# A change to a kernel

A Trainium2 kernel in raw Bass. Each change is traced through the code before it is run; then its result is given, and at the end why.

## The inputs

From the reference program:

~~~python
kernel_name = 'mk_adj_resnorm_d2_adj_r2_885b19'
~~~

The reference program's inputs, by name, type and shape:

~~~text
x: float32 [16, 512, 128]
adj: float32 [16, 512, 512]
L0_gnn_w_se: float32 [3, 128]
L0_gnn_b_se: float32 [3]
L0_gnn_conv1_w: float32 [128, 128, 1]
L0_gnn_bn1_g: float32 [128]
L0_gnn_bn1_b: float32 [128]
L0_gnn_bn1_m: float32 [128]
L0_gnn_bn1_v: float32 [128]
L0_gnn_conv2_w: float32 [128, 128, 17]
L0_gnn_bn2_g: float32 [128]
L0_gnn_bn2_b: float32 [128]
L0_gnn_bn2_m: float32 [128]
L0_gnn_bn2_v: float32 [128]
L0_gnn_w_msg: float32 [128, 128]
L0_gnn_b_msg: float32 [128]
L0_gnn_w_ih: float32 [384, 256]
L0_gnn_b_ih: float32 [384]
L0_gnn_w_hh: float32 [384, 128]
L0_gnn_b_hh: float32 [384]
L1_gnn_W1: float32 [5, 128, 256]
L1_gnn_b1: float32 [5, 256]
L1_gnn_W2: float32 [5, 256, 128]
L1_gnn_b2: float32 [5, 128]
L1_gnn_fusion_w: float32 [5]
~~~

## The kernel

This version passes the check below. Parts that the changes do not touch are left out, as marked.

~~~python
import numpy as np
import concourse.bass as bass
from concourse import mybir
from contextlib import ExitStack
B, N, D = 16, 512, 128
TAPS = 17
PAD = (TAPS - 1) // 2
EPS = 1e-5
GROUPS = [list(range(25)), [0, 1, 2, 3, 4, 5, 6, 7, 8], [0, 9, 10, 11, 12, 13, 14],
          [6, 7, 8, 12, 13, 14], [3, 4, 5, 9, 10, 11]]
HID = 256
GN = 25
SLOT = 32
PAIRS = B // 2
GSIZE = [2 * len(g) for g in GROUPS]
GOFF = [sum(GSIZE[:g]) for g in range(len(GROUPS))]
CC = sum(GSIZE)
NG = len(GROUPS)
CH = N // D
HALF = N // 2
G3 = (TAPS + 1) // 3
PH = HALF + PAD
KD = 24
# ... lines 24 to 39 left out
NV = 14
C_SEL = 0
C_SELT = C_SEL + CC
C_SAME = C_SELT + 64
C_G5 = C_SAME + CC
C_G5T = C_G5 + NG
C_ID = C_G5T + CC
C_ROW = C_ID + D
C_ONE = C_ROW + 3
C_MH = C_ONE + 1
NCONST = C_MH + 8
# ... lines 51 to 68 left out
def gnn_kernel(nc, xT, adjT, consts, vecs, w_rows, b_rows, w_c1, w_c2, w_ih, w_hh, w_msg, b_msg,
# ... lines 70 to 72 left out
    ALU = mybir.AluOpType
    ACT = mybir.ActivationFunctionType
    AX = mybir.AxisListType
    ctx = ExitStack()
    with ctx:
        def sb(name, shape, dt=fp32):
            return ctx.enter_context(nc.sbuf_tensor(name, shape, dt))
        def sem(name):
            return ctx.enter_context(nc.semaphore(name))
        def full(ap):
            return ap.bitcast(fp32)
        cst = sb("cst", [128, NCONST])
# ... lines 85 to 104 left out
        x_h = [sb(f"x_h{p}", [128, N], fp32r) for p in range(2)]
        x_l = [sb(f"x_l{p}", [128, N], fp32r) for p in range(2)]
        adj = [sb(f"adj{p}", [128, CH, N]) for p in range(2)]
        uab = sb("uab", [64, 2 * N]); u = uab[:, 0:N]; ab = uab[:, N:2 * N]; val = sb("val", [64, N]); val_h = sb("val_h", [64, N], fp32r)
        left = sb("left", [KD, N], fp32r); right = sb("right", [KD, N], fp32r)
        h1 = sb("h1", [128, 2 * PH + 2])
        dd = sb("dd", [128, 2, PH]); dd_h = sb("dd_h", [128, 2, PH], fp32r); dd_l = sb("dd_l", [128, 2, PH], fp32r)
        sd = sb("sd", [128, 2, 2, PH]); sd_h = sb("sd_h", [128, 2, 2, PH], fp32r); sd_l = sb("sd_l", [128, 2, 2, PH], fp32r)
        am = sb("am", [128, CH, N])
        am_h = sb("am_h", [128, CH, N], fp32r); am_l = sb("am_l", [128, CH, N], fp32r)
        mt = sb("mt", [128, N])
        m_h = [sb(f"m_h{p}", [128, N], fp32r) for p in range(2)]
        m_l = [sb(f"m_l{p}", [128, N], fp32r) for p in range(2)]
        n_h = sb("n_h", [128, N], fp32r); n_l = sb("n_l", [128, N], fp32r)
        mid = sb("mid", [128, 2, HALF]); cu = sb("cu", [128, N]); cv = sb("cv", [128, N])
        c_h = sb("c_h", [128, N], fp32r); c_l = sb("c_l", [128, N], fp32r)
        rt = sb("rt", [128, N]); r1 = rt; zt = sb("zt", [128, N])
        gg = sb("gg", [128, N]); tt = sb("tt", [128, N]); nn = sb("nn", [128, N])
        yn = sb("yn", [128, CH, D]); st = sb("st", [128, CH, 6]); mv = sb("mv", [128, CH, 2]); base = sb("base", [128, CH + 1]); rs = sb("rs", [128, CH + 1])
        yo = [sb(f"yo{p}", [128, CH, D]) for p in range(2)]
        x1 = sb("x1", [64, PAIRS, D])
        bd = sb("bd", [64, PAIRS, 64])
# ... lines 127 to 131 left out
        ring = [ctx.enter_context(nc.psum_tensor(f"ring{i}", [128, N], fp32)) for i in range(2)]
        p_outer = ctx.enter_context(nc.psum_tensor("p_outer", [128, N], fp32))
        p_middle = ctx.enter_context(nc.psum_tensor("p_middle", [128, N], fp32))
        p_r, p_z, p_gi, p_gh = [ctx.enter_context(nc.psum_tensor(n, [128, N], fp32)) for n in ("p_r", "p_z", "p_gi", "p_gh")]
# ... lines 136 to 141 left out
        s_deg = sem("s_deg"); s_dg = sem("s_dg"); s_dpow = sem("s_dpow"); s_dinv = sem("s_dinv")
        s_fw = sem("s_fw"); s_fe = sem("s_fe"); s_wcol = sem("s_wcol")
        s_x = [sem(f"s_x{p}") for p in range(2)]
        s_adj = [sem(f"s_adj{p}") for p in range(2)]
        s_xh = sem("s_xh"); s_xl = sem("s_xl"); s_xk = sem("s_xk")
        s_rows = sem("s_rows"); s_u0 = sem("s_u0"); s_u = sem("s_u"); s_ab = sem("s_ab"); s_val = sem("s_val"); s_valh = sem("s_valh")
        s_left = sem("s_left"); s_right = sem("s_right")
        s_c1 = sem("s_c1"); s_h1 = sem("s_h1"); s_dd = sem("s_dd"); s_ddh = sem("s_ddh"); s_ddl = sem("s_ddl")
        s_sd = sem("s_sd"); s_sdh = sem("s_sdh"); s_sdl = sem("s_sdl")
        s_msg = sem("s_msg"); s_mt = sem("s_mt"); s_mh = sem("s_mh"); s_ml = sem("s_ml")
        s_d = [sem(f"s_d{c}") for c in range(CH)]; s_e = [sem(f"s_e{c}") for c in range(CH)]
        s_am = [sem(f"s_am{c}") for c in range(CH)]; s_amh = sem("s_amh"); s_aml = sem("s_aml")
        s_outer = sem("s_outer"); s_middle = sem("s_middle"); s_mid = sem("s_mid"); s_mids = sem("s_mids"); s_cu = sem("s_cu"); s_cv = sem("s_cv"); s_ch = sem("s_ch"); s_cl = sem("s_cl")
        s_nmp = sem("s_nmp"); s_nh = sem("s_nh"); s_nl = sem("s_nl")
        s_gx = sem("s_gx"); s_gn = sem("s_gn"); s_gr = sem("s_gr"); s_gi = sem("s_gi"); s_gz = sem("s_gz")
        s_rt = sem("s_rt"); s_zt = sem("s_zt"); s_r1 = sem("s_r1"); s_gg = sem("s_gg"); s_tt = sem("s_tt"); s_nn = sem("s_nn")
        s_ya = sem("s_ya"); s_yb = sem("s_yb"); s_y2 = sem("s_y2")
        s_t = sem("s_t"); s_yn = sem("s_yn"); s_st = sem("s_st"); s_mv = sem("s_mv"); s_base = sem("s_base"); s_rs = sem("s_rs"); s_grow = sem("s_grow"); s_yo = sem("s_yo")
        s_out = [sem(f"s_out{p}") for p in range(2)]
        s_spread = sem("s_spread"); s_columns = sem("s_columns"); s_combined = sem("s_combined"); s_msel = sem("s_msel")
        s_gathered = sem("s_gathered"); s_agT = sem("s_agT"); s_first = sem("s_first"); s_hid0 = sem("s_hid0"); s_hid1 = sem("s_hid1")
# ... lines 163 to 165 left out
        HP = 4
        LOTS = [(0, 4), (4, PAIRS - 1), (PAIRS - 1, PAIRS)]
        EARLY, LATE = (0, 1), (2,)
        def part(t, a, rows, width):
            flat = t[:] if len(t.shape) == 2 else t[:].rearrange("p a b -> p (a b)")
            return flat[0:rows, a:a + PAIRS * width].rearrange("p (j w) -> p j w", w=width)
# ... lines 172 to 183 left out
        BC_BANKS, MSEL_BANKS = (p_r, p_z), (p_gi, p_gh)
        TR_BANKS = (p_r, p_z, p_z)
# ... lines 186 to 189 left out
        TS_BANKS = (p_outer, p_middle)
        AGG2_BANKS = (ring[1], p_gh, p_r)
        SC_BANKS = (p_outer, p_middle, ring[0])
        def lot(i):
            return slice(*LOTS[i])
        def lot_size(i):
            return LOTS[i][1] - LOTS[i][0]
        def pairs(h):
            return slice(HP * h, HP * h + HP)
        def group(g):
            return slice(GOFF[g], GOFF[g] + GSIZE[g])
        def banked(bank_, rows, width, count=HP):
            return bank_[0:rows, 0:count * width].rearrange("p (j w) -> p j w", w=width)
        def cols(bank_, g):
            return bank_[:, 0:(PAIRS - 1) * GSIZE[g]].rearrange("p (j w) -> p j w", w=GSIZE[g])
        ERL = slice(0, PAIRS - 1)
        class GroupsPE:
            def spread(self, pe, mm):
                pe.wait_ge(s_diag, 2)
                for h in range(2):
                    mm(BC_BANKS[h][0:CC, 0:HP * CC], cst[0:CC, C_SAME:C_SAME + CC], diag[:, pairs(h), :]).then_inc(s_spread, 1)
            def combine(self, pe, mm):
                for h in range(2):
                    pe.wait_ge(s_columns, h + 1)
                    mm(MSEL_BANKS[h][0:64, 0:HP * CC], cst[0:CC, C_SELT:C_SELT + 64], ac[0:CC, pairs(h), :]).then_inc(s_combined, 1)
            def aggregate(self, pe, mm, i):
                for n, j in enumerate(range(*LOTS[i])):
                    last = mm(TR_BANKS[i][:, CC * n:CC * n + CC], x1[:, j, :], msel[:, j, :])
                last.then_inc(s_gathered, 1)
            def first_early(self, pe, mm, groups):
                for g in groups:
                    for k in range(2):
                        if g == 2:
                            pe.wait_ge((s_rt, s_zt)[k], B)
                        if g >= 3:
                            pe.wait_ge((s_hid0, s_hid1)[k], g - 2)
                        if (g, k) == (1, 1):
                            pe.wait_ge(s_gg, B)
                        mm(cols(W1_BANKS[(2 * g + k) % 6], g), gw1[:, g, D * k:D * k + D],
                           agT[:, ERL, group(g)]).then_inc(s_first, 1)
            def second_early(self, pe, mm, groups):
                for g in groups:
                    pe.wait_ge(s_hid0, g + 1); pe.wait_ge(s_hid1, g + 1)
                    if g in (1, 2):
                        pe.wait_ge((s_hid0, s_hid1)[g - 1], 3)
                    if g >= 3:
                        pe.wait_ge(s_sT, g - 2)
                    for k in range(2):
                        last = mm(cols(W2_BANKS[g % 3], g), gw2[:, g, k, :], hT[k][:, ERL, group(g)], k == 0, k == 1)
                    last.then_inc(s_second, 1)
            def first_late(self, pe, mm):
                pe.wait_ge(s_agT, 3)
                for k in range(2):
                    for g in range(NG):
                        last = mm(W1_LATE[k][:, group(g)], gw1[:, g, D * k:D * k + D], agT[:, PAIRS - 1, group(g)])
                    last.then_inc(s_first, 1)
            def second_late(self, pe, mm):
                for k in range(2):
                    pe.wait_ge((s_hid0, s_hid1)[k], NG + 1)
                    for g in range(NG):
                        last = mm(W2_LATE[0:CC, 0:D], hz[:, k, g, :], gw2[:, g, k, :], g == 0 and k == 0, g == NG - 1 and k == 1)
                last.then_inc(s_second, 1)
            def back(self, pe, mm, i):
                for n, j in enumerate(range(*LOTS[i])):
                    last = nc.tensor.transpose(TS_BANKS[i][0:CC, D * n:D * n + D], sT[:, j, :], cst[:, C_ID:C_ID + D])
                last.then_inc(s_back, 1)
            def aggregate2(self, pe, mm, i):
                pe.wait_ge(s_bias, 32)
                pe.wait_ge(s_ss, i + 1)
                for n, j in enumerate(range(*LOTS[i])):
                    last = mm(AGG2_BANKS[i][0:CC, D * n:D * n + D], ac[:, j, :], ss[:, j, :])
                last.then_inc(s_agg2, 1)
            def residual(self, pe, mm, i):
                mm(SC_BANKS[i][0:64, 0:D * lot_size(i)], cst[0:64, C_ID:C_ID + 64], x1[:, lot(i), :], True, False)
            def scatter(self, pe, mm, i):
                pe.wait_ge(s_o2, i + 1)
                first = i in EARLY
                mm(SC_BANKS[i][0:64, 0:D * lot_size(i)], cst[0:CC, C_SELT:C_SELT + 64], o2[:, lot(i), :], first, True).then_inc(s_scattered, 1)
        class GroupsAct:
            def combined(self, act):
                for h in range(2):
                    act.wait_ge(s_combined, h + 1)
                    nc.scalar.activation(msel[:, pairs(h), :], banked(MSEL_BANKS[h], 64, CC), ACT.Copy).then_inc(s_msel, 1)
            def channels(self, act, i):
                act.wait_ge(s_gathered, i + 1)
                nc.scalar.activation(agT[:, lot(i), :], banked(TR_BANKS[i], 128, CC, lot_size(i)), ACT.Copy).then_inc(s_agT, 1)
            def hidden(self, act, g):
                act.wait_ge(s_first, 2 * g + 1)
                nc.scalar.activation(hT0[:, ERL, group(g)], cols(W1_BANKS[(2 * g) % 6], g), ACT.Relu,
                                     bias=gb1[:, g, 0:1]).then_inc(s_hid0, 1)
            def hidden_late(self, act):
                act.wait_ge(s_hz, 1)
                act.wait_ge(s_first, 2 * NG + 1)
                for g in range(NG):
                    last = nc.scalar.activation(hz[:, 0, g, group(g)], W1_LATE[0][:, group(g)], ACT.Relu, bias=gb1[:, g, 0:1])
                last.then_inc(s_hid0, 1)
            def support(self, act, g):
                act.wait_ge(s_second, g + 1)
                nc.scalar.activation(sT[:, ERL, group(g)], cols(W2_BANKS[g % 3], g), ACT.Copy).then_inc(s_sT, 1)
            def rows_early(self, act, i):
                act.wait_ge(s_back, i + 1)
                nc.scalar.activation(ss[0:CC, lot(i), :], banked(TS_BANKS[i], CC, D, lot_size(i)), ACT.Copy).then_inc(s_ss, 1)
            def rows_late(self, act):
                act.wait_ge(s_second, NG + 1)
                nc.scalar.activation(ss[0:CC, PAIRS - 1, :], W2_LATE[0:CC, 0:D], ACT.Copy).then_inc(s_ss, 1)
            def weigh(self, act, i):
                act.wait_ge(s_wcol, 3)
                act.wait_ge(s_agg2, i + 1)
                nc.scalar.activation(o2[:, lot(i), :], banked(AGG2_BANKS[i], CC, D, lot_size(i)), ACT.Relu,
                                     scale=wcol[:, 0:1]).then_inc(s_o2, 1)
        def residual_sum(j):
            return SC_BANKS[2][0:64, 0:D] if j == PAIRS - 1 else yfin[:, j, :]
        def groups_power(pool, e):
            js = lot(e)
            pool.wait_ge(s_gmv, e + 1)
            nc.gpsimd.tensor_scalar(gbase[:, js], gmv[:, js, 1], 1.0, EPS, ALU.mult, ALU.add).then_inc(s_gbase, 1)
            pool.wait_ge(s_gbase, e + 1)
            nc.gpsimd.tensor_tensor(grs[:, js], gbase[:, js], cst[0:64, C_MH:C_MH + js.stop - js.start], ALU.pow).then_inc(s_grs, 1)
        class GroupsDVE:
            def prepare(self, dve):
                TT, TS = nc.vector.tensor_tensor, nc.vector.tensor_scalar
                dve.wait_ge(s_fe, 1)
                nc.vector.tensor_tensor_reduce(out=fw[:], in0=fe[:], in1=cst[0:CC, C_G5:C_G5 + NG], scale=1.0, scalar=0.0,
                                               op0=ALU.mult, op1=ALU.add, accum_out=fs[:, 3:4]).then_inc(s_wcol, 1)
                nc.vector.reciprocal(fs[:, 0:1], fs[:, 2:3]).then_inc(s_wcol, 1)
                dve.wait_ge(s_wcol, 2)
                TT(wcol[:], fs[:, 3:4], fs[:, 0:1], ALU.mult).then_inc(s_wcol, 1)
            def columns(self, dve):
                for h in range(2):
                    dve.wait_ge(s_spread, h + 1)
                    nc.vector.tensor_tensor(ac[0:CC, pairs(h), :], ac[0:CC, pairs(h), :], banked(BC_BANKS[h], CC, CC), ALU.mult).then_inc(s_columns, 1)
            def hidden(self, dve, g):
                dve.wait_ge(s_first, 2 * g + 2)
                nc.vector.tensor_scalar(hT1[:, ERL, group(g)], cols(W1_BANKS[(2 * g + 1) % 6], g), gb1[:, g, 1:2], 0.0,
                                        ALU.add, ALU.max).then_inc(s_hid1, 1)
            def hidden_late(self, dve):
                dve.wait_ge(s_hz, 1)
                dve.wait_ge(s_first, 2 * NG + 2)
                for g in range(NG):
                    last = nc.vector.tensor_scalar(hz[:, 1, g, group(g)], W1_LATE[1][:, group(g)], gb1[:, g, 1:2], 0.0,
                                                   ALU.add, ALU.max)
                last.then_inc(s_hid1, 1)
            def sums(self, dve, i):
                dve.wait_ge(s_scattered, i + 1)
                if i in EARLY:
                    nc.vector.tensor_tensor(yfin[:, lot(i), :], banked(SC_BANKS[i], 64, D, lot_size(i)), x1[:, lot(i), :], ALU.add).then_inc(s_zz, 1)
                    dve.wait_ge(s_zz, i + 1)
                for j in range(*LOTS[i]):
                    last = nc.vector.bn_stats(gst[:, j, :], residual_sum(j))
                last.then_inc(s_gst, 1)
            def moments(self, dve, e):
                dve.wait_ge(s_gst, e + 1)
                for j in range(*LOTS[e]):
                    last = nc.vector.bn_aggr(gmv[:, j, :], gst[:, j, :])
                last.then_inc(s_gmv, 1)
            def normalise(self, dve, i):
                dve.wait_ge(s_gmv, i + 1); dve.wait_ge(s_grs, i + 1)
                for j in range(*LOTS[i]):
                    last = nc.vector.tensor_scalar(yfin[:, j, :], residual_sum(j), gmv[:, j, 0:1], grs[:, j:j + 1], ALU.subtract, ALU.mult)
                last.then_inc(s_yfin, 1)
        g_pe, g_act, g_dve = GroupsPE(), GroupsAct(), GroupsDVE()
        block = ctx.enter_context(nc.Block())
        def after(eng, semaphore, n):
            if not isinstance(n, int) or n > 0:
                eng.wait_ge(semaphore, n)
        def batches(eng, step):
            step(0, 0, lambda k: k)
            step(1, 1, lambda k: 1 + k)
            with eng.Fori(1, PAIRS - 1) as i:
                for p in range(2):
                    known = {}
                    def count(k, p=p, known=known):
                        if k not in known:
                            known[k] = eng.snap(i * 2 + (p + k))
                        return known[k]
                    step(count(0), p, count)
            step(B - 2, 0, lambda k: B - 2 + k)
            step(B - 1, 1, lambda k: B - 1 + k)
        def dma_count(n, p, k):
            v = n(k)
            if isinstance(v, int):
                return 16 * (v // 2 + 1)
            return (v - p) * 8 + 16
        def static(b, value):
            return isinstance(b, int) and b == value
        def halves(t, start):
            return t[:, start:start + 2 * PH].rearrange("p (i s) -> p s i", s=2)
        def sums_differences(TT, eng, n, k):
            after(eng, s_h1, n(k + 1)); after(eng, s_sdh, n(k)); after(eng, s_sdl, n(k))
            TT(sd[:, 0], halves(h1, 1), halves(h1, 0), ALU.add)
            TT(sd[:, 1], halves(h1, 1), halves(h1, 0), ALU.subtract).then_inc(s_sd, 1)
        S_ROWS, S_C1, S_MSG, S_T, S_NMP, S_D0 = 0, 1, 2, 3, 4, 5
        def bank(p, k):
            return ring[(9 * p + k) % 2]
        FIRST_MSG = p_z
        GATE = {"r": 0, "z": 1, "n": 2}
        def store_groups(eng, i, q):
            j0, j1 = LOTS[i]
            eng.wait_ge(s_out[q], 16 * (j1 + 1))
            eng.wait_ge(s_yfin, i + 1)
            eng.dma_start(out[2 * j0 + q:2 * j1:2, 0:GN, :].rearrange("j n d -> n j d"),
                          yfin[SLOT * q:SLOT * q + GN, j0:j1, :]).then_inc(s_fin, 16)
        @block.sync
        def _(sp):
# ... lines 394 to 417 left out
            def step(b, p, n):
                if not (static(b, B - 2) or static(b, B - 1)):
                    after(sp, s_xl, n(1)); after(sp, s_xh, n(1)); after(sp, s_xk, n(1)); after(sp, s_msg, n(1))
                    sp.dma_start(xin[p][:], xT[b + 2, :, :]).then_inc(s_x[p], 16)
                    if static(b, 0):
                        sp.wait_ge(s_am[0], 1); sp.wait_ge(s_am[1], 1); sp.wait_ge(s_am[2], 1)
                    after(sp, s_am[CH - 1], n(1))
                    sp.dma_start(adj[p][:], adjT[b + 2, :, :].rearrange("(c p) n -> p c n", p=128)).then_inc(s_adj[p], 16)
                if not static(b, 0):
                    store(b - 1, 1 - p, n(0))
            def store(b, p, count):
                after(sp, s_yo, count)
                sp.dma_start(out[b, :, :].rearrange("(c p) d -> p c d", p=128), yo[p][:]).then_inc(s_out[p], 16)
            batches(sp, step)
            sp.wait_ge(s_combined, 2); sp.wait_ge(s_aml, B)
            sp.dma_start(ac[CC:CC + NG, :, :], consts[0:NG, C_G5T:C_G5T + CC].unsqueeze(1).broadcast_to([NG, PAIRS, CC])).then_inc(s_bias, 16)
            sp.dma_start(ss[CC:CC + NG, :, :], g_b2.unsqueeze(1).broadcast_to([NG, PAIRS, D])).then_inc(s_bias, 16)
            store(B - 1, 1, B)
            for i in range(3):
                for q in range(2):
                    if (i, q) != (2, 1):
                        store_groups(sp, i, q)
            sp.wait_ge(s_fin, 96)
        @block.tensor
        def _(pe):
            def mm(out_, w, x, start=True, stop=True):
                return nc.tensor.matmul(out_, w, x, start=start, stop=stop, skip_group_check=True)
            def mm3(out_, w_h, w_l, v_h, v_l, start=True, stop=True):
                mm(out_, w_h, v_h, start, False)
                mm(out_, w_h, v_l, False, False)
                return mm(out_, w_l, v_h, False, stop)
            def rows(p, n, k):
                after(pe, s_xh, n(k + 1)); after(pe, s_xl, n(k + 1))
                to = bank(1 - p, S_ROWS)
                mm(to[:], wrow_hl[:], x_h[p][:])
                mm(to[0:64, :], wrow_hl[:, 0:64], x_l[p][:], False, True).then_inc(s_rows, 1)
            def conv1(p, n, k):
                mm3(bank(1 - p, S_C1)[:], wc1_h[:], wc1_l[:], x_h[p][:], x_l[p][:]).then_inc(s_c1, 1)
            def msg(p, to):
                for c in range(CH):
                    last = mm(to[:, D * c:D * c + D], xin[p][:, D * c:D * c + D], wmsg[:])
                last.then_inc(s_msg, 1)
            def dist(p, c):
                mm(bank(1 - p, S_D0 + c)[:], left[:, D * c:D * c + D], right[:]).then_inc(s_d[c], 1)
            pe.wait_ge(s_xh, 1); pe.wait_ge(s_xl, 1); pe.wait_ge(s_w1s, 2)
            conv1(0, None, 0)
            pe.wait_ge(s_w1s, 4)
            mm3(bank(1, S_ROWS)[0:64, :], wrow_hl[:, 0:64], wrow_hl[:, 64:128], x_h[0][:], x_l[0][:]).then_inc(s_rows, 1)
            pe.wait_ge(s_wmsgd, 16)
            msg(0, FIRST_MSG)
            def conv_part(out_, w_h, w_l, v_h, v_l, first):
                count = w_h.shape[1]
                for g in range(count):
                    par, i = (3 * g + first) % 2, (3 * g + first) // 2
                    last = mm3(out_, w_h[:, g, :], w_l[:, g, :], v_h[:, par, i:i + HALF], v_l[:, par, i:i + HALF],
                               g == 0, g == count - 1)
                return last
            def gate(out_, name, source, v_h, v_l, start, stop):
                cols = slice(D * GATE[name], D * GATE[name] + D)
                return mm3(out_[:], wg_h[:, source, cols], wg_l[:, source, cols], v_h[:], v_l[:], start, stop)
            def transposes(p, q):
                for c in range(CH):
                    last = nc.tensor.transpose(bank(p, S_T)[:, D * c:D * c + D], y2[:, D * c:D * c + D], cst[:, C_ID:C_ID + D])
                last.then_inc(s_t, 1)
# ... lines 482 to 500 left out
            def step(b, p, n):
                q = 1 - p
                more = not static(b, B - 1)
                def differences_part():
                    after(pe, s_sdh, n(1)); after(pe, s_sdl, n(1))
                    after(pe, s_mid, n(0))
                    if static(b, 0):
                        pe.wait_ge(s_whi, 3); pe.wait_ge(s_wlo, 2)
                    if static(b, 1):
                        pe.wait_ge(s_dg, 1)
                    conv_part(p_middle[:, HALF:N], w3_h, w3_l, sd_h[:, 1], sd_l[:, 1], 1)
                def sums_part():
                    if static(b, 0):
                        pe.wait_ge(s_whi, 4); pe.wait_ge(s_wlo, 3)
                    conv_part(p_middle[:, 0:HALF], w2_h, w2_l, sd_h[:, 0], sd_l[:, 0], 1).then_inc(s_middle, 1)
# ... lines 516 to 520 left out
                def last_taps():
                    if static(b, 0):
                        pe.wait_ge(s_whi, 2); pe.wait_ge(s_w4l, 1)
                    conv_part(p_outer[:, HALF:N], w4_h, w4_l, dd_h, dd_l, 1).then_inc(s_outer, 1)
                if static(b, 0):
# ... lines 526 to 533 left out
                    dist(0, 3)
                    pe.wait_ge(s_mt, 1)
                if static(b, B - 1):
                    pe.wait_ge(s_rt, B - 1); pe.wait_ge(s_zt, B - 1)
# ... lines 538 to 566 left out
                if static(b, 0):
                    adjacency(1)
                else:
                    sums_part()
                if static(b, B - 1):
                    pe.wait_ge(s_msel, 2)
                    pe.wait_ge(s_grow, B - 2)
                    for i in EARLY:
                        g_pe.aggregate(pe, mm, i)
                after(pe, s_amh, n(1)); after(pe, s_aml, n(1)); after(pe, s_mh, n(1)); after(pe, s_ml, n(1))
                if more:
                    after(pe, s_mt, n(2))
                else:
                    after(pe, s_e[2], n(1))
                for c in range(CH):
                    cols = slice(D * c, D * c + D)
                    last = mm3(bank(p, S_NMP)[:], m_h[p][:, cols], m_l[p][:, cols], am_h[:, c, :], am_l[:, c, :],
                               c == 0, c == CH - 1)
                last.then_inc(s_nmp, 1)
                if more:
                    after(pe, s_left, n(2)); after(pe, s_right, n(2))
                    if static(b, 0):
                        pe.wait_ge(s_h1, 2)
                    after(pe, s_yn, n(0))
                    dist(q, 0)
                if static(b, 0):
                    pe.wait_ge(s_wgs, 2)
# ... lines 594 to 645 left out
        def _(act):
            A = nc.scalar.activation
            def rows_parts(p, n, k):
                after(act, s_rows, n(k + 1)); after(act, s_val, n(k))
                A(ab, bank(1 - p, S_ROWS)[64:128, :], ACT.Copy)
                A(u, bank(1 - p, S_ROWS)[0:64, :], ACT.Identity, bias=brow[:, 0:1]).then_inc(s_u0, 1)
            def rows_factor(n, k):
                after(act, s_u, n(k + 1))
                A(ab, u, ACT.Identity, bias=cst[0:64, C_ROW + 1:C_ROW + 2], scale=cst[0:64, C_ROW:C_ROW + 1]).then_inc(s_ab, 1)
            def first_conv(p, n, k):
                after(act, s_c1, n(k + 1)); after(act, s_dd, n(k)); after(act, s_sd, n(k))
                A(h1[:, PAD:PAD + N], bank(1 - p, S_C1)[:], ACT.Relu, bias=prm[:, P_A1:P_A1 + 1],
                  scale=prm[:, P_S1:P_S1 + 1]).then_inc(s_h1, 1)
            def sums_high(n, k):
                after(act, s_sd, n(k + 1)); after(act, s_middle, n(k)); after(act, s_sdl, n(k))
                A(sd_h[:], sd[:], ACT.Copy).then_inc(s_sdh, 1)
            def keep_x(p, n, k):
                after(act, s_ya, n(k - 1)); after(act, s_cu, n(k - 1))
                A(xkeep[p][:], xin[p][:], ACT.Copy).then_inc(s_xk, 1)
            def msg_high(p, n, k):
                after(act, s_mt, n(k + 1)); after(act, s_nmp, n(k - 1))
                A(m_h[p][:], mt[:], ACT.Relu).then_inc(s_mh, 1)
            def exps(p, n, k, c):
                after(act, s_d[c], n(k + 1)); after(act, s_amh, n(k)); after(act, s_aml, n(k))
                A(am[:, c, :], bank(1 - p, S_D0 + c)[:], ACT.Exp).then_inc(s_e[c], 1)
            act.wait_ge(s_w2d[0], 16)
            A(w1_h[:], wc2[:, 0::3, :], ACT.Copy).then_inc(s_whi, 1)
            z = lambda k: k
            act.wait_ge(s_zero, 4); act.wait_ge(s_prm, 7)
            first_conv(0, z, 0)
            act.wait_ge(s_w2d[2], 16)
            A(w4_h[:], wc2[:, 2::3, :], ACT.Copy).then_inc(s_whi, 1)
            act.wait_ge(s_brow, 16); act.wait_ge(s_cst, 16)
            act.wait_ge(s_rows, 1)
            A(u, bank(1, S_ROWS)[0:64, :], ACT.Identity, bias=brow[:, 0:1]).then_inc(s_u, 1)
            rows_factor(z, 0)
            sums_high(z, 0)
            msg_high(0, z, 0)
            act.wait_ge(s_wsum, 2)
            A(w3_h[:], wsum[:, 1], ACT.Copy).then_inc(s_whi, 1)
            exps(0, z, 0, 0)
            exps(0, z, 0, 1)
            act.wait_ge(s_wsum, 3)
            A(w2_h[:], wsum[:, 0], ACT.Copy).then_inc(s_whi, 1)
            exps(0, z, 0, 2)
            exps(0, z, 0, 3)
# ... lines 692 to 694 left out
            def node_rows(p, n, k):
                after(act, s_t, n(k + 1)); after(act, s_yo, n(k))
                A(yn[:].rearrange("p c d -> p (c d)"), bank(p, S_T)[:], ACT.Copy).then_inc(s_yn, 1)
            def candidate(n, k):
                after(act, s_tt, n(k + 1)); after(act, s_yb, n(k))
                A(nn[:], tt[:], ACT.Tanh, bias=vec[:, V_IN:V_IN + 1]).then_inc(s_nn, 1)
            def step(b, p, n):
                q = 1 - p
                more = not static(b, B - 1)
                if not static(b, 0):
                    candidate(n, -1)
                if more and not static(b, 0):
                    rows_parts(q, n, 1)
                for c in range(CH):
                    after(act, s_am[c], n(1))
                after(act, s_nmp, n(0))
                A(am_h[:], am[:], ACT.Copy).then_inc(s_amh, 1)
                if static(b, 0):
                    rows_parts(q, n, 1)
                    act.wait_ge(s_wgd, 32)
                    A(wg_h[:], wg[:], ACT.Copy).then_inc(s_wgs, 1)
                    act.wait_ge(s_wlo, 3); act.wait_ge(s_w4l, 1)
                    for h in range(2):
                        act.wait_ge(s_sel1m, h + 1)
                        A(sel1[:, pairs(h), :], banked((p_r, p_z)[h], 64, CC), ACT.Copy).then_inc(s_sel1, 1)
                if more:
                    rows_factor(n, 1)
# ... lines 722 to 727 left out
                    node_rows(p, n, -1)
                if more:
                    msg_high(q, n, 1)
                after(act, s_middle, n(1)); after(act, s_mids, n(0))
                A(mid[:, 0, :], p_middle[:, 0:HALF], ACT.Identity, bias=prm[:, P_A2:P_A2 + 1], scale=prm[:, P_H2:P_H2 + 1])
                A(mid[:, 1, :], p_middle[:, HALF:N], ACT.Identity, scale=prm[:, P_H2:P_H2 + 1]).then_inc(s_mid, 1)
                if more and not static(b, 0):
                    sums_high(n, 1)
                if static(b, B - 1):
                    for i in EARLY:
                        g_act.channels(act, i)
                after(act, s_nmp, n(1)); after(act, s_gn, n(0))
                A(n_h[:], bank(p, S_NMP)[:], ACT.Copy).then_inc(s_nh, 1)
                if static(b, 0):
                    sums_high(n, 1)
                if more:
                    exps(q, n, 1, 0)
                after(act, s_cv, n(1)); after(act, s_gz, n(0))
                A(c_h[:], cv[:], ACT.Relu).then_inc(s_ch, 1)
                if more:
                    for c in range(1, CH):
# ... lines 749 to 776 left out
        def _(pool):
            TT, TS = nc.gpsimd.tensor_tensor, nc.gpsimd.tensor_scalar
# ... lines 779 to 787 left out
            def rows_sum(n, k):
                after(pool, s_u0, n(k))
                TT(u, u, ab, ALU.add).then_inc(s_u, 1)
            def rows_val(n, k):
                after(pool, s_u, n(k + 1)); after(pool, s_ab, n(k + 1)); after(pool, s_valh, n(k))
                after(pool, s_left, n(k)); after(pool, s_right, n(k))
                TT(val[:], u, ab, ALU.mult).then_inc(s_val, 1)
            def sums_low(n, k):
                after(pool, s_sd, n(k + 1)); after(pool, s_sdh, n(k + 1)); after(pool, s_middle, n(k))
                TT(sd_l[:], sd[:], full(sd_h[:]), ALU.subtract).then_inc(s_sdl, 1)
            def mask(p, n, k, c):
                if c == 0:
                    after(pool, s_adj[p], dma_count(n, p, k))
                after(pool, s_e[c], n(k + 1))
                TT(am[:, c, :], am[:, c, :], adj[p][:, c, :], ALU.mult).then_inc(s_am[c], 1)
            def powers(n, k):
                after(pool, s_base, n(k + 1))
                after(pool, s_yo, n(k))
                TT(rs[:], base[:], cst[:, C_MH:C_MH + CH + 1], ALU.pow).then_inc(s_rs, 1)
            pool.wait_ge(s_w2d[0], 16)
            nc.gpsimd.tensor_copy(wsum[:, 0, G3 - 1:G3, :], wc2[:, TAPS - 2:TAPS - 1, :])
            pool.wait_ge(s_w2d[2], 16)
            TT(wsum[:, 0, 0:G3 - 1, :], wc2[:, 0:TAPS - 2:3, :], wc2[:, 2::3, :], ALU.add).then_inc(s_wsum, 1)
            pool.wait_ge(s_whi, 2)
            TT(w4_l[:], wc2[:, 2::3, :], full(w4_h[:]), ALU.subtract).then_inc(s_w4l, 1)
            rows_val(lambda k: k, 0)
            pool.wait_ge(s_w2d[1], 16); pool.wait_ge(s_wsum, 1)
# ... lines 815 to 855 left out
        def _(dve):
            TT, TS, STT, CP = nc.vector.tensor_tensor, nc.vector.tensor_scalar, nc.vector.scalar_tensor_tensor, nc.vector.tensor_copy
# ... lines 858 to 860 left out
            def split_x(p, n, k):
                after(dve, s_x[p], dma_count(n, p, k)); after(dve, s_gx, n(k - 1))
                CP(x_h[p][:], xin[p][:]).then_inc(s_xh, 1)
                after(dve, s_xh, n(k + 1))
                TT(x_l[p][:], xin[p][:], full(x_h[p][:]), ALU.subtract).then_inc(s_xl, 1)
            split_x(0, lambda k: k, 0)
            dve.wait_ge(s_wc1d, 16)
            CP(wc1_h[:], wc1[:]).then_inc(s_w1s, 1)
            dve.wait_ge(s_w1s, 1)
            TT(wc1_l[:], wc1[:], full(wc1_h[:]), ALU.subtract).then_inc(s_w1s, 1)
            dve.wait_ge(s_wrowd, 16)
            CP(wrow_hl[:, 0:64], wrow[:]).then_inc(s_w1s, 1)
            dve.wait_ge(s_w1s, 3)
            TT(wrow_hl[:, 64:128], wrow[:], full(wrow_hl[:, 0:64]), ALU.subtract).then_inc(s_w1s, 1)
            dve.wait_ge(s_pow, 1)
            TT(prm[:, P_S1:P_S1 + 1], vec[:, V_G1:V_G1 + 1], prm[:, P_RS:P_RS + 1], ALU.mult).then_inc(s_prm, 1)
# ... lines 877 to 881 left out
            dve.wait_ge(s_prm, 5)
            TT(prm[:, P_A1:P_A1 + 1], vec[:, V_B1:V_B1 + 1], prm[:, P_T1:P_T1 + 1], ALU.subtract).then_inc(s_prm, 1)
            dve.wait_ge(s_prm, 6)
            TT(prm[:, P_A2:P_A2 + 1], vec[:, V_B2:V_B2 + 1], prm[:, P_T2:P_T2 + 1], ALU.subtract)
# ... lines 886 to 890 left out
            def left_right(n, k):
                after(dve, s_val, n(k + 1))
                CP(val_h[:], val[:]).then_inc(s_valh, 1)
                after(dve, s_valh, n(k + 1)); after(dve, s_d[CH - 1], n(k))
                STT(left[:], full(val_h[0:KD, :]), cst[0:KD, C_ROW + 2:C_ROW + 3], val[0:KD, :], ALU.mult, ALU.add).then_inc(s_left, 1)
                STT(right[:], full(val_h[32:32 + KD, :]), cst[32:32 + KD, C_ROW + 2:C_ROW + 3], val[32:32 + KD, :],
                    ALU.mult, ALU.add).then_inc(s_right, 1)
            def differences(n, k):
                after(dve, s_h1, n(k + 1)); after(dve, s_ddl, n(k)); after(dve, s_ddh, n(k))
                TT(dd[:], halves(h1, 0), halves(h1, 2), ALU.subtract).then_inc(s_dd, 1)
                after(dve, s_dd, n(k + 1)); after(dve, s_outer, n(k))
                CP(dd_h[:], dd[:]).then_inc(s_ddh, 1)
                after(dve, s_ddh, n(k + 1))
                TT(dd_l[:], dd[:], full(dd_h[:]), ALU.subtract).then_inc(s_ddl, 1)
            def msg_sum(n, k, source):
                after(dve, s_msg, n(k + 1)); after(dve, s_mh, n(k)); after(dve, s_ml, n(k))
                TT(mt[:].rearrange("p (c d) -> p c d", c=CH), source[:].rearrange("p (c d) -> p c d", c=CH),
                   bmsg[:].unsqueeze(1).broadcast_to([128, CH, D]), ALU.add).then_inc(s_mt, 1)
            def msg_low(p, n, k):
                after(dve, s_mh, n(k + 1)); after(dve, s_mt, n(k + 1))
                STT(m_l[p][:], mt[:], 0.0, full(m_h[p][:]), ALU.max, ALU.subtract).then_inc(s_ml, 1)
            zero = lambda k: k
            dve.wait_ge(s_whi, 1)
            TT(w1_l[:], wc2[:, 0::3, :], full(w1_h[:]), ALU.subtract).then_inc(s_wlo, 1)
            dve.wait_ge(s_zero, 4)
            differences(zero, 0)
            sums_differences(TT, dve, zero, 0)
            dve.wait_ge(s_bmsg, 16)
            msg_sum(zero, 0, FIRST_MSG)
            left_right(zero, 0)
            dve.wait_ge(s_w2d[1], 16); dve.wait_ge(s_wsum, 2)
            TT(wsum[:, 0], wsum[:, 0], wc2[:, 1::3, :], ALU.add).then_inc(s_wsum, 1)
            dve.wait_ge(s_whi, 3)
            TT(w3_l[:], wsum[:, 1], full(w3_h[:]), ALU.subtract).then_inc(s_wlo, 1)
            dve.wait_ge(s_whi, 4)
            TT(w2_l[:], wsum[:, 0], full(w2_h[:]), ALU.subtract).then_inc(s_wlo, 1)
            dve.wait_ge(s_adj[0], 16)
            for c in range(CH // 2):
                dve.wait_ge(s_e[c], 1)
                TT(am[:, c, :], am[:, c, :], adj[0][:, c, :], ALU.mult).then_inc(s_am[c], 1)
            def adjacency(stage):
                if stage == 0:
# ... lines 933 to 943 left out
            def gate_mid(n, k):
                after(dve, s_rt, n(k + 1)); after(dve, s_gg, n(k))
                TS(r1[:], rt[:], 0.5, 0.5, ALU.mult, ALU.add).then_inc(s_r1, 1)
                after(dve, s_r1, n(k + 1)); after(dve, s_gx, n(k + 1)); after(dve, s_tt, n(k))
                STT(gg[:], p_gh[:], vec[:, V_HN:V_HN + 1], r1[:], ALU.add, ALU.mult).then_inc(s_gg, 1)
                after(dve, s_gg, n(k + 1)); after(dve, s_gi, n(k + 1)); after(dve, s_nn, n(k))
                TT(tt[:], p_gi[:], gg[:], ALU.add).then_inc(s_tt, 1)
            def result(p, n, k, between=lambda: None):
                after(dve, s_zt, n(k + 1)); after(dve, s_xk, n(k + 1)); after(dve, s_y2, n(k))
                STT(ya, zt[:], 3.0, xkeep[p][:], ALU.add, ALU.mult).then_inc(s_ya, 1)
                between()
                after(dve, s_nn, n(k + 1))
                STT(yb, zt[:], -1.0, nn[:], ALU.add, ALU.mult).then_inc(s_yb, 1)
                after(dve, s_ya, n(k + 1)); after(dve, s_yb, n(k + 1)); after(dve, s_t, n(k))
                TT(y2, ya, yb, ALU.subtract).then_inc(s_y2, 1)
            def stats(n, k):
                after(dve, s_yn, n(k + 1)); after(dve, s_mv, n(k))
                for c in range(CH):
                    last = nc.vector.bn_stats(st[:, c, :], yn[:, c, :])
                last.then_inc(s_st, 1)
                after(dve, s_st, n(k + 1)); after(dve, s_base, n(k)); after(dve, s_yo, n(k))
            def moments(n, k):
                for c in range(CH):
                    last = nc.vector.bn_aggr(mv[:, c, :], st[:, c, :])
                last.then_inc(s_mv, 1)
                after(dve, s_mv, n(k + 1)); after(dve, s_rs, n(k))
                TS(base[:, 0:CH], mv[:, :, 1], 1.0 + EPS, 4 * EPS * EPS, ALU.mult, ALU.add)
                TS(base[:, CH:CH + 1], mv[:, 0, 1:2], 1.0, 4 * EPS, ALU.mult, ALU.add).then_inc(s_base, 1)
            def normalise(q, n, k, pair):
                after(dve, s_mv, n(k + 1)); after(dve, s_rs, n(k + 1))
                TS(x1[SLOT * q:SLOT * q + GN, pair, :], yn[0:GN, 0, :], mv[0:GN, 0, 0:1], rs[0:GN, CH:CH + 1],
                   ALU.subtract, ALU.mult).then_inc(s_grow, 1)
                dve.wait_ge(s_out[q], dma_count(n, q, k))
                for c in range(CH):
                    last = TS(yo[q][:, c, :], yn[:, c, :], mv[:, c, 0:1], rs[:, c:c + 1], ALU.subtract, ALU.mult)
                last.then_inc(s_yo, 1)
            def conv_sum(n):
                after(dve, s_mids, n(1)); after(dve, s_cu, n(1))
                TT(cv[:], cu[:], cv[:], ALU.add).then_inc(s_cv, 1)
            def step(b, p, n):
                q = 1 - p
                more = not static(b, B - 1)
                if more:
                    split_x(q, n, 1)
                if not static(b, 0):
                    gate_mid(n, -1)
                    result(q, n, -1)
                if static(b, B - 1):
                    g_dve.columns(dve)
                if static(b, 0):
                    msg_low(0, n, 0)
                    dve.wait_ge(s_bdd, 32); dve.wait_ge(s_cst, 16)
                    TT(bd[:], bd[:], cst[0:64, C_ID:C_ID + 64].unsqueeze(1).broadcast_to([64, PAIRS, 64]), ALU.add).then_inc(s_bdi, 1)
                after(dve, s_outer, n(1)); after(dve, s_cv, n(0)); after(dve, s_xk, n(1))
                STT(cu[:, 0::2], p_outer[:, 0:HALF], prm[:, P_S2:P_S2 + 1], xkeep[p][:, 0::2], ALU.mult, ALU.add)
                STT(cu[:, 1::2], p_outer[:, HALF:N], prm[:, P_N2:P_N2 + 1], xkeep[p][:, 1::2], ALU.mult, ALU.add).then_inc(s_cu, 1)
                after(dve, s_amh, n(1)); after(dve, s_nmp, n(0))
                TT(am_l[:], am[:], full(am_h[:]), ALU.subtract).then_inc(s_aml, 1)
                if static(b, B - 1):
                    g_dve.prepare(dve)
                if more:
                    msg_sum(n, 1, bank(p, S_MSG))
                if static(b, 0):
                    dve.wait_ge(s_wgs, 1)
                    TT(wg_l[:], wg[:], full(wg_h[:]), ALU.subtract).then_inc(s_wgs, 1)
                    adjacency(0)
                if more:
# ... lines 1011 to 1017 left out
                after(dve, s_nh, n(1)); after(dve, s_gn, n(0))
                TT(n_l[:], bank(p, S_NMP)[:], full(n_h[:]), ALU.subtract).then_inc(s_nl, 1)
                if not static(b, 0) and not static(b, B - 1):
                    moments(n, -1)
                if not static(b, B - 1):
                    conv_sum(n)
                after(dve, s_ch, n(1)); after(dve, s_cv, n(1)); after(dve, s_gz, n(0))
                STT(c_l[:], cv[:], 0.0, full(c_h[:]), ALU.max, ALU.subtract).then_inc(s_cl, 1)
                if static(b, B - 1):
                    moments(n, -1)
                if static(b, 0):
                    adjacency(1)
                    dve.wait_ge(s_gd, 64)
                    nc.vector.reduce_max(fs[:, 0:1], fw[:], AX.X).then_inc(s_fw, 1)
                    dve.wait_ge(s_fw, 1)
                    TS(fs[:, 1:2], fs[:, 0:1], -1.0, None, ALU.mult).then_inc(s_fw, 1)
                if more:
                    msg_low(q, n, 1)
                if not static(b, 0):
                    normalise(q, n, -1, pair_of(b, p, n))
            def pair_of(b, p, n):
                if isinstance(b, int):
                    return (b - 1) // 2
                return loop_pair[0] - (1 - p)
            loop_pair = [None]
            step(0, 0, lambda k: k)
            step(1, 1, lambda k: 1 + k)
# ... lines 1045 to 1048 left out
                    def count(k, p=p, known=known):
                        if k not in known:
                            known[k] = dve.snap(i * 2 + (p + k))
                        return known[k]
# ... lines 1053 to 1073 left out
def kernel(x, adj, L0_gnn_w_se, L0_gnn_b_se, L0_gnn_conv1_w, L0_gnn_bn1_g, L0_gnn_bn1_b, L0_gnn_bn1_m, L0_gnn_bn1_v,
# ... lines 1075 to 1103 left out
    args = [nc.dram_tensor(name, v.shape, mybir.dt.from_np(v.dtype), kind="ExternalInput").ap() for name, v in arrays.items()]
    args.append(nc.dram_tensor("out", (B, N, D), mybir.dt.float32, kind="ExternalOutput").ap())
# ... lines 1106 to 1109 left out
~~~

## The check

Each version is built for the chip and then run in the instruction-level simulator with its race detector on. The run must end, and the outputs must be finite and agree with the reference within bounds. A version can fail by a data race, a semaphore race, a deadlock, NaN or inf, wrong values, a read of memory that it has not written, or a refusal by the build. The simulator fills memory that was never written with NaN and refuses most reads of bytes that still belong to an earlier tile.

## Change 1, to the kernel above

~~~diff
--- before.py
+++ after.py
@@ -111,10 +111,8 @@
         dd = sb("dd", [128, 2, PH]); dd_h = sb("dd_h", [128, 2, PH], fp32r); dd_l = sb("dd_l", [128, 2, PH], fp32r)
         sd = sb("sd", [128, 2, 2, PH]); sd_h = sb("sd_h", [128, 2, 2, PH], fp32r); sd_l = sb("sd_l", [128, 2, 2, PH], fp32r)
         am = sb("am", [128, CH, N])
-        am_h = sb("am_h", [128, CH, N], fp32r); am_l = sb("am_l", [128, CH, N], fp32r)
         mt = sb("mt", [128, N])
-        m_h = [sb(f"m_h{p}", [128, N], fp32r) for p in range(2)]
-        m_l = [sb(f"m_l{p}", [128, N], fp32r) for p in range(2)]
+        mr = [sb(f"mr{p}", [128, N]) for p in range(2)]
         n_h = sb("n_h", [128, N], fp32r); n_l = sb("n_l", [128, N], fp32r)
         mid = sb("mid", [128, 2, HALF]); cu = sb("cu", [128, N]); cv = sb("cv", [128, N])
         c_h = sb("c_h", [128, N], fp32r); c_l = sb("c_l", [128, N], fp32r)
@@ -148,9 +146,9 @@
         s_left = sem("s_left"); s_right = sem("s_right")
         s_c1 = sem("s_c1"); s_h1 = sem("s_h1"); s_dd = sem("s_dd"); s_ddh = sem("s_ddh"); s_ddl = sem("s_ddl")
         s_sd = sem("s_sd"); s_sdh = sem("s_sdh"); s_sdl = sem("s_sdl")
-        s_msg = sem("s_msg"); s_mt = sem("s_mt"); s_mh = sem("s_mh"); s_ml = sem("s_ml")
+        s_msg = sem("s_msg"); s_mt = sem("s_mt"); s_mr = sem("s_mr")
         s_d = [sem(f"s_d{c}") for c in range(CH)]; s_e = [sem(f"s_e{c}") for c in range(CH)]
-        s_am = [sem(f"s_am{c}") for c in range(CH)]; s_amh = sem("s_amh"); s_aml = sem("s_aml")
+        s_am = [sem(f"s_am{c}") for c in range(CH)];
         s_outer = sem("s_outer"); s_middle = sem("s_middle"); s_mid = sem("s_mid"); s_mids = sem("s_mids"); s_cu = sem("s_cu"); s_cv = sem("s_cv"); s_ch = sem("s_ch"); s_cl = sem("s_cl")
         s_nmp = sem("s_nmp"); s_nh = sem("s_nh"); s_nl = sem("s_nl")
         s_gx = sem("s_gx"); s_gn = sem("s_gn"); s_gr = sem("s_gr"); s_gi = sem("s_gi"); s_gz = sem("s_gz")
@@ -429,7 +427,7 @@
                 after(sp, s_yo, count)
                 sp.dma_start(out[b, :, :].rearrange("(c p) d -> p c d", p=128), yo[p][:]).then_inc(s_out[p], 16)
             batches(sp, step)
-            sp.wait_ge(s_combined, 2); sp.wait_ge(s_aml, B)
+            sp.wait_ge(s_combined, 2); sp.wait_ge(s_nmp, B)
             sp.dma_start(ac[CC:CC + NG, :, :], consts[0:NG, C_G5T:C_G5T + CC].unsqueeze(1).broadcast_to([NG, PAIRS, CC])).then_inc(s_bias, 16)
             sp.dma_start(ss[CC:CC + NG, :, :], g_b2.unsqueeze(1).broadcast_to([NG, PAIRS, D])).then_inc(s_bias, 16)
             store(B - 1, 1, B)
@@ -573,15 +571,14 @@
                     pe.wait_ge(s_grow, B - 2)
                     for i in EARLY:
                         g_pe.aggregate(pe, mm, i)
-                after(pe, s_amh, n(1)); after(pe, s_aml, n(1)); after(pe, s_mh, n(1)); after(pe, s_ml, n(1))
+                after(pe, s_mr, n(1))
                 if more:
                     after(pe, s_mt, n(2))
                 else:
                     after(pe, s_e[2], n(1))
                 for c in range(CH):
-                    cols = slice(D * c, D * c + D)
-                    last = mm3(bank(p, S_NMP)[:], m_h[p][:, cols], m_l[p][:, cols], am_h[:, c, :], am_l[:, c, :],
-                               c == 0, c == CH - 1)
+                    after(pe, s_am[c], n(1))
+                    last = mm(bank(p, S_NMP)[:], mr[p][:, D * c:D * c + D], am[:, c, :], c == 0, c == CH - 1)
                 last.then_inc(s_nmp, 1)
                 if more:
                     after(pe, s_left, n(2)); after(pe, s_right, n(2))
@@ -664,9 +661,9 @@
                 A(xkeep[p][:], xin[p][:], ACT.Copy).then_inc(s_xk, 1)
             def msg_high(p, n, k):
                 after(act, s_mt, n(k + 1)); after(act, s_nmp, n(k - 1))
-                A(m_h[p][:], mt[:], ACT.Relu).then_inc(s_mh, 1)
+                A(mr[p][:], mt[:], ACT.Relu).then_inc(s_mr, 1)
             def exps(p, n, k, c):
-                after(act, s_d[c], n(k + 1)); after(act, s_amh, n(k)); after(act, s_aml, n(k))
+                after(act, s_d[c], n(k + 1)); after(act, s_nmp, n(k))
                 A(am[:, c, :], bank(1 - p, S_D0 + c)[:], ACT.Exp).then_inc(s_e[c], 1)
             act.wait_ge(s_w2d[0], 16)
             A(w1_h[:], wc2[:, 0::3, :], ACT.Copy).then_inc(s_whi, 1)
@@ -705,10 +702,6 @@
                     candidate(n, -1)
                 if more and not static(b, 0):
                     rows_parts(q, n, 1)
-                for c in range(CH):
-                    after(act, s_am[c], n(1))
-                after(act, s_nmp, n(0))
-                A(am_h[:], am[:], ACT.Copy).then_inc(s_amh, 1)
                 if static(b, 0):
                     rows_parts(q, n, 1)
                     act.wait_ge(s_wgd, 32)
@@ -734,6 +727,8 @@
                 if more and not static(b, 0):
                     sums_high(n, 1)
                 if static(b, B - 1):
+                    for c in range(CH):
+                        act.wait_ge(s_am[c], B)
                     for i in EARLY:
                         g_act.channels(act, i)
                 after(act, s_nmp, n(1)); after(act, s_gn, n(0))
@@ -903,12 +898,9 @@
                 after(dve, s_ddh, n(k + 1))
                 TT(dd_l[:], dd[:], full(dd_h[:]), ALU.subtract).then_inc(s_ddl, 1)
             def msg_sum(n, k, source):
-                after(dve, s_msg, n(k + 1)); after(dve, s_mh, n(k)); after(dve, s_ml, n(k))
+                after(dve, s_msg, n(k + 1)); after(dve, s_mr, n(k))
                 TT(mt[:].rearrange("p (c d) -> p c d", c=CH), source[:].rearrange("p (c d) -> p c d", c=CH),
                    bmsg[:].unsqueeze(1).broadcast_to([128, CH, D]), ALU.add).then_inc(s_mt, 1)
-            def msg_low(p, n, k):
-                after(dve, s_mh, n(k + 1)); after(dve, s_mt, n(k + 1))
-                STT(m_l[p][:], mt[:], 0.0, full(m_h[p][:]), ALU.max, ALU.subtract).then_inc(s_ml, 1)
             zero = lambda k: k
             dve.wait_ge(s_whi, 1)
             TT(w1_l[:], wc2[:, 0::3, :], full(w1_h[:]), ALU.subtract).then_inc(s_wlo, 1)
@@ -991,14 +983,11 @@
                 if static(b, B - 1):
                     g_dve.columns(dve)
                 if static(b, 0):
-                    msg_low(0, n, 0)
                     dve.wait_ge(s_bdd, 32); dve.wait_ge(s_cst, 16)
                     TT(bd[:], bd[:], cst[0:64, C_ID:C_ID + 64].unsqueeze(1).broadcast_to([64, PAIRS, 64]), ALU.add).then_inc(s_bdi, 1)
                 after(dve, s_outer, n(1)); after(dve, s_cv, n(0)); after(dve, s_xk, n(1))
                 STT(cu[:, 0::2], p_outer[:, 0:HALF], prm[:, P_S2:P_S2 + 1], xkeep[p][:, 0::2], ALU.mult, ALU.add)
                 STT(cu[:, 1::2], p_outer[:, HALF:N], prm[:, P_N2:P_N2 + 1], xkeep[p][:, 1::2], ALU.mult, ALU.add).then_inc(s_cu, 1)
-                after(dve, s_amh, n(1)); after(dve, s_nmp, n(0))
-                TT(am_l[:], am[:], full(am_h[:]), ALU.subtract).then_inc(s_aml, 1)
                 if static(b, B - 1):
                     g_dve.prepare(dve)
                 if more:
@@ -1031,8 +1020,6 @@
                     nc.vector.reduce_max(fs[:, 0:1], fw[:], AX.X).then_inc(s_fw, 1)
                     dve.wait_ge(s_fw, 1)
                     TS(fs[:, 1:2], fs[:, 0:1], -1.0, None, ALU.mult).then_inc(s_fw, 1)
-                if more:
-                    msg_low(q, n, 1)
                 if not static(b, 0):
                     normalise(q, n, -1, pair_of(b, p, n))
             def pair_of(b, p, n):
~~~

### Trace

1. The hunks in order.
 - Buffers: `am_h`, `am_l`, `m_h`, `m_l` go; `mr[p]`, fp32 [128, 512], arrives.
 - Semaphores: `s_mh`, `s_ml`, `s_amh`, `s_aml` go; `s_mr` arrives.
 - Sync: the wait before the `ac`/`ss` bias DMAs becomes `s_nmp >= B`.
 - PE: three fp32r products per chunk become one product of `mr` and `am`, with waits on `s_mr` and on each `s_am[c]`.
 - ACT: `msg_high` writes `mr`; `exps` waits on `s_nmp`; the `am_h` copy and its waits go; `s_am[c] >= B` is added before `channels`.
 - DVE: `msg_sum` waits on `s_mr`; `msg_low`, its calls and the `am_l` subtraction go.

2. Operand legality and space. `mm(bank(p, S_NMP)[:], mr[p][:, D*c:D*c+D], am[:, c, :], ...)` has a 128x128 stationary operand and a 128x512 moving operand, both in fp32. The output is 512 fp32 words, one 2 KiB bank, which the Trainium skill gives as the limit of one matmul. The flags are start at c = 0 and stop at c = 3, so the first product clears the bits and the other three add. Per partition 16 + 8 KiB leave and 4 KiB arrive, so space shrinks.

3. Can `am` be read before its mask ends? At b = 0, n(1) = 1. DVE increments `s_am[0]` and `s_am[1]` after multiplying by `adj[0]`; other masks go through `mask`, which increments the same per-chunk semaphore. In a middle trip, b = 7, PE waits for `s_am[c] >= 8`, eight batches of that chunk. At b = 15 it waits for 16. Each wait precedes its own chunk's matmul.

4. Can the next batch's exponential overwrite `am` during the product? `exps(q, n, 1, c)` waits on `s_nmp >= n(1)`. At b = 0 that is 1, and `s_nmp` rises on the fourth chunk's matmul. The skill has matmuls start and complete in program order, so this covers the three earlier reads too. At b = 7 the value is 8. The initial `exps(0, z, 0, c)` uses n(0) = 0 and needs no wait. The old copies no longer decouple the two, so the WAR edge now rests on `s_nmp >= n(1)`.

5. Does that longer wait close a cycle? PE issues the products of batch b before `dist(q, 0)` for batch b + 1. They need `s_am` of batch b, whose exponentials ACT issued one step earlier. They also need `s_mt >= b + 2`; DVE's `msg_sum(n, 1, ...)` supplies it after `s_msg >= b + 2` and `s_mr >= b + 1`. The latter was given by `msg_high` in the preceding step, or before step 0. ACT's `n_h` already waits on `s_nmp >= n(1)` ahead of `exps`, so the added wait on that queue is already met. In the last step PE uses `s_e[2] >= 16`, already available. No printed cycle results.

6. `mr` and `mt` as a pair. At b = 7, p = 1, `msg_high(q, n, 1)` fills `mr[0]` for batch 8; its previous reader was batch 6. The wait `s_nmp >= n(0)` is 7, the count after batch 6. `s_mt >= 9` gives the new sum. DVE rewrites `mt` for batch 8 only after `s_mr >= 8`, so the Relu of batch 7 has read it. The first two fills have no earlier reader. At b = 15 PE waits for `s_mr >= 16`, produced in step 14.

7. Bank reuse. For p = 0, `bank(0, S_NMP)` is ring[0], as is `bank(0, S_MSG)`. `s_mt >= n(2)` is retained and shows that DVE read the message out. Distance chunks 0 and 2 also used ring[0]; `s_am[0]` follows `s_e[0]`, so chunk 0 was read before the first product, and PE's earlier wait on `s_e[2]` covers chunk 2. `dist(q, 0)` then uses ring[1] after `s_yn >= n(0)`, as before.

8. Could another increment meet a wait on `s_am[0]`, since DVE adds the first count and the pool later ones? The pool's count 2 follows `s_e[0] = 2`, which follows `s_nmp = 1`, which follows PE's wait for count 1. The sequence is ordered. `s_mr` has one incrementing engine.

9. What did the removed ACT copy order incidentally? It stood behind all `s_am[c]`, so in the last step later ACT writes followed the last reads of `adj`. The added `act.wait_ge(s_am[c], B)` restores this ahead of the `agT` writes. The homes of `agT`, `msel`, `ac` and `ss` are in left-out lines. Whether `msel`, written by `combined`, needed the same edge cannot be read off here.

10. What did `s_aml` order? DVE writes `cu`, reading `p_outer`, before the old subtraction, so PE's wait on `s_aml` also showed that `p_outer` had been read. Is that edge lost? The first conv taps and their waits are left out, so a direct `s_cu` wait there cannot be confirmed. Printed `differences_part` has the matching direct wait `after(pe, s_mid, n(0))` for `p_middle`. The last-step use of `W1_BANKS` is likewise not printed. This stays open, with no printed fault.

11. The Sync wait. If `ss` lies over `am`, `s_aml` is no longer enough because PE is now the last reader; `s_nmp >= 16` is that last read. This fits the moved lifetime.

12. Values. `mr` is Relu of `mt`; the removed halves together represented the same value, as did `am_h + am_l`. The old form dropped the low-low term; the full fp32 product replaces it. Nothing printed points to a larger error.

13. Weighing. The riskiest access is the in-place reuse of `am` against PE's direct read, closed by `after(pe, s_am[c], n(1))` and `after(act, s_d[c], n(k + 1)); after(act, s_nmp, n(k))`. The remaining risk is a data race through an ordering edge in unprinted aliases or bank uses. The printed lines support a pass.

Verdict before the run: it passes the check (chance of passing: 77 in 100).

### Result

The version passed the check. It also gave the right result on a Trainium2 chip.

## Why change 1 passed

A near version failed with a data race:

~~~text
RaceCondition: Single-core race (core 0)
WRITE(adj1) without proper synchronization with prior op READ(adj1) which is Pool instruction #202, but this WRITE is only synchronized with Pool instructions through #201.
Prior Instruction I-1887 :  PL TensorTensor wait:S[s_e0]>=16 out=[dt.float32@am_set:[[2048, 128], [1, 512]]] in=[dt.float32@am_set:[[2048, 128], [1, 512]], dt.float32@adj1_set:[[2048, 128], [1, 512]]] op=AluOpType.mult  update:S[s_am0]++1
Current Instruction I-1596 : ACT Activation wait:S[s_gathered]>=1 out=[dt.float32@adj1_set:[[2048, 128], [1, 424]]] in=[dt.float32@p_r_set:[[512, 128], [1, 424]], 0, 1, 0] func=ActivationFunctionType.Copy  update:S[s_agT]++1
~~~

From that version to this one:

~~~diff
--- before.py
+++ after.py
@@ -728,4 +728,6 @@
                     sums_high(n, 1)
                 if static(b, B - 1):
+                    for c in range(CH):
+                        act.wait_ge(s_am[c], B)
                     for i in EARLY:
                         g_act.channels(act, i)
~~~

The place where it could most easily have broken is the `agT` write in the last step. The near version's message names `I-1596`, ACT's Copy from `p_r_set` under `S[s_gathered]>=1`. It writes 424 words of `adj1_set`: four pairs of `CC` = 106, so `agT` shares memory with `adj[1]`. Its counterpart, `I-1887`, is Pool's chunk 0 mask, which reads `adj1` after `s_e0>=16` and raises `s_am0`.

`s_gathered` cannot order the two. PE issues `g_pe.aggregate` before the `after(pe, s_am[c], n(1))` waits of the product, so the gather may finish while batch 15 is still being masked.

In the kernel before change 1, ACT ran `after(act, s_am[c], n(1))` for all four chunks, 16 in the last step, ahead of the `am_h` copy and so ahead of `channels`. Change 1 removes that block. The two added lines, `for c in range(CH):` and `act.wait_ge(s_am[c], B)`, restore the edge directly before `g_act.channels`.

The deciding rule, from the message and the code: a write over `adj1` needs a wait that covers Pool's last read. The message names chunk 0 only. The two early writes of `agT` cover 7 × 106 = 742 words and a chunk has 512, so chunk 1 is likely exposed in the same way without the wait; the offset of `agT` in `adj[1]` is in left-out lines.

The trace in hindsight. Step 9 decided it: it names what the removed copy ordered by accident and ties "later ACT writes followed the last reads of `adj`" to the added wait. The home of `agT` lay in left-out lines; the message confirms it as `adj1`. Step 13 ranks the reuse of `am` riskiest, while the near failure was at the place of step 9. The `msel` doubt of step 9 and the `p_outer` doubt of step 10 rest on left-out lines; the simulator run with its race detector reports no race there, without showing which line orders them. Step 11 stays conditional on where `ss` lies. The chip's right result agrees with step 12 on values.

To carry over. When a change removes an instruction together with its waits, list which later writes on that queue were ordered by those waits, above all writes into memory reused under another name, and check that each such write still has a wait covering the last reader.
